# Reworked hand-over from routing to the expert loop: per-tile first-block gather, transposes and split, one-shot load of block counts, engine warm-up, earlier weight and pad transfers

A Trainium2 kernel in raw Bass, reviewed for correctness before it was run.

## The reference

~~~python
import numpy as np
import jax
import jax.numpy as jnp
def _softmax(x, axis=-1):
    return jax.nn.softmax(x, axis=axis)
def _gelu(x):
    return jax.nn.gelu(x, approximate=True)
def _silu(x):
    return jax.nn.silu(x)
def _sigmoid(x):
    return jax.nn.sigmoid(x)
def _layernorm(x, axis=-1, eps=1e-05):
    m = jnp.mean(x, axis=axis, keepdims=True)
    v = jnp.var(x, axis=axis, keepdims=True)
    return (x - m) / jnp.sqrt(v + eps)
def _scatter_add(tgt, idx, src, axis=0):
    return tgt.at[idx].add(src)
def _segment_sum(src, seg, n):
    return jax.ops.segment_sum(src, seg, n)
kernel_name = 'mk_adaln_d1_jaxref_r4_f38356'
def setup_inputs(seed: int=0):
    np.random.seed(seed)
    _w = jnp.asarray
    def _L0_attn_setup():
        import jax, jax.numpy as jnp
        import numpy as np
        HEADS = 16
        DIM_HEAD = 64
        SCALE = DIM_HEAD ** (-0.5)
        key = jax.random.key(seed)
        k1, k2, k3 = jax.random.split(key, 3)
        B, N, D = (4, 1024, 256)
        inner = HEADS * DIM_HEAD
        x = jax.random.normal(k1, (B, N, D), dtype=jnp.float32)
        w_qkv = jax.random.normal(k2, (D, 3 * inner), dtype=jnp.float32) * D ** (-0.5)
        w_out = jax.random.normal(k3, (inner, D), dtype=jnp.float32) * inner ** (-0.5)
        b_out = jnp.zeros((D,), dtype=jnp.float32)
        return {'x': x, 'w_qkv': w_qkv, 'w_out': w_out, 'b_out': b_out}
    _L0_attn_in = _L0_attn_setup()
    def _L0_ffn_setup():
        import jax, jax.numpy as jnp
        import numpy as np
        B, S, F, E, K = (4, 256, 256, 8, 2)
        H = 4 * F
        key = jax.random.key(seed)
        ks = jax.random.split(key, 7)
        def xavier(k, shape):
            fan_in, fan_out = (shape[-2], shape[-1])
            scale = jnp.sqrt(6.0 / (fan_in + fan_out))
            return jax.random.uniform(k, shape, jnp.float32, -scale, scale)
        return {'x': jax.random.normal(ks[0], (B, S, F), jnp.float32), 'Wg': xavier(ks[1], (F, E)), 'bg': jnp.zeros((E,), jnp.float32), 'W1': xavier(ks[2], (E, F, H)), 'b1': jnp.zeros((E, H), jnp.float32), 'W2': xavier(ks[3], (E, H, F)), 'b2': jnp.zeros((E, F), jnp.float32)}
    _L0_ffn_in = _L0_ffn_setup()
    _L0_c = _w((lambda *s: np.random.randn(*s).astype(np.float32) * 0.05)(1, 256))
    _L0_wmod = _w((lambda *s: np.random.randn(*s).astype(np.float32) * 0.05)(256, 6 * 256) * 256 ** (-0.5))
    _d = {'L0_attn_x': _L0_attn_in['x'], 'L0_attn_w_qkv': _L0_attn_in['w_qkv'], 'L0_attn_w_out': _L0_attn_in['w_out'], 'L0_attn_b_out': _L0_attn_in['b_out'], 'L0_ffn_Wg': _L0_ffn_in['Wg'], 'L0_ffn_bg': _L0_ffn_in['bg'], 'L0_ffn_W1': _L0_ffn_in['W1'], 'L0_ffn_b1': _L0_ffn_in['b1'], 'L0_ffn_W2': _L0_ffn_in['W2'], 'L0_ffn_b2': _L0_ffn_in['b2'], 'L0_c': _L0_c, 'L0_wmod': _L0_wmod}
    _x0 = _d['L0_attn_x']
    _d['L0_attn_x'] = jax.random.normal(jax.random.fold_in(jax.random.key(seed), 1), (1, 4096, 256), dtype=_x0.dtype)
    del _x0
    return _d
def reference(L0_attn_x, L0_attn_w_qkv, L0_attn_w_out, L0_attn_b_out, L0_ffn_Wg, L0_ffn_bg, L0_ffn_W1, L0_ffn_b1, L0_ffn_W2, L0_ffn_b2, L0_c, L0_wmod):
    def _L0_attn_ref(x, w_qkv, w_out, b_out):
        import jax, jax.numpy as jnp
        import numpy as np
        HEADS = 16
        DIM_HEAD = 64
        SCALE = DIM_HEAD ** (-0.5)
        B, N, D = x.shape
        inner = HEADS * DIM_HEAD
        qkv = x @ w_qkv
        q, k, v = jnp.split(qkv, 3, axis=-1)
        def to_heads(t):
            return t.reshape(B, N, HEADS, DIM_HEAD).transpose(0, 2, 1, 3)
        q, k, v = (to_heads(q), to_heads(k), to_heads(v))
        q = jax.nn.softmax(q * SCALE, axis=-1)
        k = jax.nn.softmax(k, axis=-2)
        context = jnp.einsum('bhnd,bhne->bhde', q, k)
        out = jnp.einsum('bhde,bhnd->bhne', context, v)
        out = out.transpose(0, 2, 1, 3).reshape(B, N, inner)
        return out @ w_out + b_out
    def _L0_ffn_ref(x, Wg, bg, W1, b1, W2, b2):
        import jax, jax.numpy as jnp
        import numpy as np
        B, S, F, E, K = (4, 256, 256, 8, 2)
        H = 4 * F
        gate_probs = jax.nn.softmax(x @ Wg + bg, axis=-1)
        k = K
        _, top_idx = jax.lax.top_k(gate_probs, k)
        expert_mask = jax.nn.one_hot(top_idx, gate_probs.shape[-1], dtype=gate_probs.dtype).sum(-2)
        selected = gate_probs * expert_mask
        selected = selected / (selected.sum(-1, keepdims=True) + 1e-08)
        h = jax.nn.gelu(jnp.einsum('bsf,efh->bseh', x, W1) + b1)
        expert_out = jnp.einsum('bseh,ehf->bsef', h, W2) + b2[None, None]
        return jnp.einsum('bsef,bse->bsf', expert_out, selected)
    x = L0_attn_x
    mod = (_silu(L0_c) @ L0_wmod).reshape(L0_c.shape[0], 6, 1, -1)
    sa, ca, ga, sb, cb, gb = (mod[:, 0], mod[:, 1], mod[:, 2], mod[:, 3], mod[:, 4], mod[:, 5])
    ga = (2 * (ga >= 0) - 1) * jnp.maximum(jnp.abs(ga), 0.25)
    gb = (2 * (gb >= 0) - 1) * jnp.maximum(jnp.abs(gb), 0.25)
    h = _layernorm(x, axis=-1) * (1 + ca) + sa
    x = x + ga * _L0_attn_ref(h, L0_attn_w_qkv, L0_attn_w_out, L0_attn_b_out)
    h = _layernorm(x, axis=-1) * (1 + cb) + sb
    x = x + gb * _L0_ffn_ref(h, L0_ffn_Wg, L0_ffn_bg, L0_ffn_W1, L0_ffn_b1, L0_ffn_W2, L0_ffn_b2)
    return x
_drawn_inputs = setup_inputs
def setup_inputs(seed=0):
    import zlib
    import numpy as np
    out = dict(_drawn_inputs(seed))
    spreads = {'L0_attn_b_out': (0.0, 0.32),
     'L0_ffn_bg': (0.0, 0.504),
     'L0_ffn_b1': (0.0, 0.512),
     'L0_ffn_b2': (0.0, 0.417)}
    factors = {}
    for name, (base, spread) in spreads.items():
        noise = np.random.default_rng([zlib.crc32(name.encode()), seed]).standard_normal(out[name].shape)
        drawn = base * np.exp(spread * noise) if base else spread * noise
        out[name] = jnp.asarray(drawn.astype(out[name].dtype))
    for name, factor in factors.items():
        out[name] = (out[name] * factor).astype(out[name].dtype)
    return out
~~~

## The kernel before

This version passed the check below.

Parts that the change does not touch are left out, as marked.

~~~python
from contextlib import ExitStack
import concourse.bass as bass
from concourse import mybir
F32 = mybir.dt.float32
F32R = mybir.dt.float32r
BF16 = mybir.dt.bfloat16
I32 = mybir.dt.int32
ALU = mybir.AluOpType
ACT = mybir.ActivationFunctionType
AX = mybir.AxisListType.X
P = 128
N = 4096
D = 256
C = D // P
HD = 1024
J = HD // P
DH = 64
TILES = N // P
ST = 4
SBN = TILES // ST
STOK = ST * P
E = 8
FH = 1024
M = FH // P
GT = 16
GROUPS = TILES // GT
PAIRS = TILES // 2
CH = 4
CHUNKS = TILES // CH
GCH = GT // CH
HB = 3
KR = 4
BT = 384
BI = BT // P
COLS = N // P
META = E + 2
ROW = D + META
MAXB = 128
UNITS = 5
EPS = 1e-5
SCALE = DH ** -0.5
BIG = 3.0e38
def bc(ap, axis, shape):
    return ap.unsqueeze(axis).to_broadcast(shape)
class Link:
    def __init__(self, eng, sem):
        self.eng, self.sem, self.base, self.n = eng, sem, 0, 0
    def link(self, ins):
        self.n += 1
        ins.then_inc(self.sem, 1)
        self.eng.wait_ge(self.sem, self.base + self.n)
    def link_apart(self, ins, turn):
        self.link(ins)
# ... lines 54 to 64 left out
def adaln_block(nc, x, w_qkv, w_out, b_out, Wg, bg, W1, b1, W2, b2, cvec, wmod, out):
    ctx = ExitStack()
    with ctx:
        def sb(name, shape, dt, stack=ctx, side=None):
            return stack.enter_context(nc.sbuf_tensor(name, shape, dt, side=side))
        def sem(name):
            return ctx.enter_context(nc.semaphore(name))
        ps = ctx.enter_context(nc.psum_tensor("ps", [P, 8, 512], F32))
# ... lines 73 to 88 left out
        wg_mod = sb("wg_mod", [P, C, E], F32)
        bg_bc = sb("bg_bc", [P, E], F32)
        b1_rows = sb("b1_rows", [E * M, P], F32)
        b1_col = sb("b1_col", [P, E, M], F32)
        c_rows = sb("c_rows", [C, P], F32)
        counts_f = sb("counts_f", [P, E], F32)
        counts = sb("counts", [P, E], I32)
        units = sb("units", [P, E], I32)
        parity = sb("parity", [P, E], I32)
        wide = sb("wide", [P, E], I32)
        narrow = sb("narrow", [P, E], I32)
        tick = sb("tick", [P, 1], F32)
        gid = sb("gid", [P, BI], I32)
        y_w = sb("y_w", [P, BI, E], F32)
        y_next = sb("y_next", [P, BI, E], F32)
        y_id = sb("y_id", [P, BI], I32)
        k_sum = sb("k_sum", [P, J], F32)
        k_rec = sb("k_rec", [P, J], F32)
        ab_stack = ExitStack()
        x_all = sb("x_all", [P, TILES, D], F32, ab_stack, "right")
# ... lines 109 to 201 left out
        xrows = nc.dram_tensor("xrows", [N + BT, ROW], F32).ap()
# ... lines 203 to 272 left out
        s_wgm = sem("s_wgm")
        s_gid = sem("s_gid")
        s_yid = sem("s_yid")
        s_counts = sem("s_counts")
        s_pad = sem("s_pad")
        s_b2 = sem("s_b2")
        s_w1raw = sem("s_w1raw")
        s_w2raw = sem("s_w2raw")
        s_whi = sem("s_whi")
        s_wlo = sem("s_wlo")
        s_wfree = sem("s_wfree")
        s_rows = sem("s_rows")
        s_meta = sem("s_meta")
        s_norm = sem("s_norm")
        s_bt = sem("s_bt")
        s_bfull = sem("s_bfull")
        s_blo = sem("s_blo")
        s_f1 = sem("s_f1")
        s_gelu = sem("s_gelu")
        s_hidhi = sem("s_hidhi")
        s_hid = sem("s_hid")
        s_f2 = sem("s_f2")
        s_y = sem("s_y")
        s_added = sem("s_added")
        s_done = sem("s_done")
        s_turn = sem("s_turn")
# ... lines 299 to 304 left out
        FOUR = 4
        ONE = 1
        THREE = 3
        DMA3 = 48
        CONSTS = 8
        IOTAS = 5
        KT, TR, CX = 4, 6, 7
        LN_OF = (0, 1, 1, 2, 2, 3, 3, 3)
        KN = SBN * J
        LAST = KN - J
        AT, IX, RT, LG = 0, 3, 4, 6
        AHEAD = 3
        RK0 = GT * E
        MA, MB, MG, MW = 4, 5, 4, 6
        XTB, Y0, Y2 = 4, 6, 3
        x_t = x.rearrange("a (t p) d -> p (a t) d", p=P)
        out_t = out[0:N, :].rearrange("(t p) d -> p t d", p=P)
        def xt_bank(s, c):
            return (TR, CX)[c] if s == 1 else 2 + c if s == 0 else c
        def three_terms(pairs):
            ops = [(a, b) for (ah, al), (bh, bl) in pairs for a, b in ((ah, bh), (ah, bl), (al, bh))]
            return [(a, b, i == 0, i == len(ops) - 1) for i, (a, b) in enumerate(ops)]
        def products(n):
            if n >= LAST + 2:
                return (n - 2,)
            if n == LAST + 1:
                return (n - 3, n - 2)
            return (n - 4, n - 3) if n >= 4 and n % 2 == 0 else ()
        def paired(m):
            return m < LAST
        def after(eng, sem_, count):
            if count > 0:
                eng.wait_ge(sem_, count)
        def block_numbers(eng):
            return [(eng.value_load(wide[0:1, e:e + 1], min_val=1, max_val=2),
                     eng.value_load(narrow[0:1, e:e + 1], min_val=1, max_val=N // P // 2)) for e in range(E)]
        def experts(numbers, body):
            for e in range(E):
                three, two = numbers[e]
                body(e, e % 2, three, two, e == E - 1)
        def block_counter(eng, name):
            reg = eng.alloc_register(name)
            eng.reg_mov(reg, 0)
            return reg
        def now(eng, reg):
            return eng.snap(reg, min_val=0, max_val=MAXB)
        block = ctx.enter_context(nc.Block())
        @block.sync
        def _(sp):
# ... lines 354 to 380 left out
            sp.wait_ge(s_al, KN)
            def load_weights(e):
                sp.dma_start(w1_raw[:, :, :], W1[e, :, :].rearrange("(c p) n -> p c n", p=P)).then_inc(s_w1raw, 16)
                sp.dma_start(w2_raw[:, :, :], W2[e, :, :].rearrange("(m p) n -> p m n", p=P)).then_inc(s_w2raw, 16)
# ... lines 385 to 388 left out
            def store_rows(c):
                sp.wait_ge(s_x1, (c + 1) * CH)
                sp.dma_start(xrows_t[:, c * CH:(c + 1) * CH, 0:D], x_all[:, c * CH:(c + 1) * CH, :]).then_inc(s_xr, 16)
            def store_weights(g):
                sp.wait_ge(s_wts, g + 1)
                sp.dma_start(xrows_t[:, g * GT:(g + 1) * GT, D:ROW], meta[:, g * GT:(g + 1) * GT, :]).then_inc(s_xr, 16)
            load_weights(0)
            sp.wait_ge(s_pad, 1)
            for i in range(BI):
                sp.dma_start(xrows[N + i * P:N + (i + 1) * P, :], pad[:, i, :]).then_inc(s_xr, 16)
            for c in range(CHUNKS):
                store_x1(c)
                store_rows(c)
                if c == GCH + 2:
                    store_weights(0)
            store_weights(1)
            sp.wait_ge(s_wlo, 1)
            load_weights(1)
            sp.wait_ge(s_idxr, 1)
            sp.dma_start(b2_bc[:, :, :].rearrange("p e d -> p (e d)"), b2.rearrange("e d -> (e d)").partition_broadcast(P)).then_inc(s_b2, 16)
            for e in range(2, E):
                sp.wait_ge(s_wfree, e - 1)
                load_weights(e)
            sp.wait_ge(s_done, 1)
        @block.gpsimd
        def _(pool):
            pool.memset(ident[:, :], 0.0).then_inc(s_pool, 1)
            pool.memset(before_bf[:, :], 1.0).then_inc(s_pool, 1)
            pool.wait_ge(s_pool, 2)
            pool.affine_select(out=ident[:, :], in_=ident[:, :], compare_op=ALU.not_equal, fill=1.0,
                               base=0, pattern=[[-1, P]], channel_multiplier=1).then_inc(s_const, 1)
            pool.affine_select(out=before_bf[:, :], in_=before_bf[:, :], compare_op=ALU.is_gt, fill=0.0,
                               base=0, pattern=[[1, P]], channel_multiplier=-1).then_inc(s_const, 1)
            pool.memset(ones_bf[:, :], 1.0).then_inc(s_const, 1)
            pool.memset(mean_w[:, :], 1.0 / D).then_inc(s_const, 1)
            pool.iota(lane[:, :], pattern=[[-1, E]], base=E, channel_multiplier=0,
                      allow_small_or_imprecise_dtypes=True).then_inc(s_const, 1)
            pool.iota(list_start[:, :], pattern=[[N, E]], base=0, channel_multiplier=0,
                      allow_small_or_imprecise_dtypes=True).then_inc(s_const, 1)
            pool.iota(list_next[:, :], pattern=[[N, E]], base=0, channel_multiplier=0,
                      allow_small_or_imprecise_dtypes=True).then_inc(s_const, 1)
            pool.memset(ctx_acc[:, :, :], 0.0).then_inc(s_const, 1)
            def w_low_k(c):
                pool.wait_ge(s_whqk, 2 * C + c + 1)
                pool.tensor_tensor(wqk_lo[:, c, HD:2 * HD], wqk_raw[:, c, HD:2 * HD], wqk_hi[:, c, HD:2 * HD].bitcast(F32), ALU.subtract).then_inc(s_wlk, 1)
            for c in range(C):
                w_low_k(c)
            def h_lo(s, c):
                pool.wait_ge(s_hhi, s * C + (c + 1))
                pool.tensor_tensor(h_q[:, s % HB, 1, c, :], h_all[:, c, s * STOK:(s + 1) * STOK], h_q[:, s % HB, 0, c, :].bitcast(F32), ALU.subtract).then_inc(s_hlo, 1)
            def q_norm(s, i):
                pool.wait_ge(s_qr, s * ST + (i + 1))
# ... lines 441 to 454 left out
            pool.iota(token_of[:, :], pattern=[[P, TILES]], base=-N, channel_multiplier=1,
                      allow_small_or_imprecise_dtypes=True).then_inc(s_iota, 1)
            pool.iota(iota_lo[:, :], pattern=[[1, P]], base=0, channel_multiplier=0,
                      allow_small_or_imprecise_dtypes=True).then_inc(s_iota, 1)
            pool.iota(iota_neg[:, :], pattern=[[-1, P]], base=0, channel_multiplier=0,
                      allow_small_or_imprecise_dtypes=True).then_inc(s_iota, 1)
            pool.iota(iota_hi[:, :], pattern=[[1, E * COLS]], base=0, channel_multiplier=0,
                      allow_small_or_imprecise_dtypes=True).then_inc(s_iota, 1)
            pool.iota(pad_row[:, :].rearrange("p (a b) -> p a b", b=BI), pattern=[[0, E * COLS // BI + 1], [P, BI]], base=0,
                      channel_multiplier=1, allow_small_or_imprecise_dtypes=True).then_inc(s_iota, 1)
            pool.wait_ge(s_whi, 2)
            pool.tensor_tensor(w1_lo[0][:, :, :], w1_raw[:, :, :], w1_hi[0][:, :, :].bitcast(F32), ALU.subtract)
            pool.wait_ge(s_whi, 4)
            pool.tensor_tensor(w2_lo[0][:, :, :], w2_raw[:, :, :], w2_hi[0][:, :, :].bitcast(F32), ALU.subtract).then_inc(s_wlo, 1)
            for c in range(CHUNKS):
                pool.wait_ge(s_xo[c], 16)
            pool.wait_ge(s_counts, 1)
            for i in range(BI):
                pool.dma_start(out[N + i * P:N + (i + 1) * P, :], pad[:, i, 0:D]).then_inc(s_added, 16)
            g = block_counter(pool, "g_pool")
            def gather(col, n):
                pool.wait_ge(s_meta, n + ONE)
                pool.wait_ge(s_bt, n + ONE)
                pool.sem_inc(s_turn_pool, 1)
                pool.tensor_copy(gid[:, :], ids[:, bass.ds(col, BI)]).then_inc(s_gid, 1)
                pool.wait_ge(s_gid, n + 1)
                pool.sem_inc(s_turn_pool, 1)
                for i in range(BI):
                    pool.indirect_dma_start(listed[:, i, :], None, xrows[:, :],
                                            bass.IndirectOffsetOnAxis(ap=gid[:, i:i + 1], axis=0)).then_inc(s_rows, 16)
            def scatter(col, gv, size):
                pool.wait_ge(s_added, now(pool, u) * 16 + DMA3)
                pool.sem_inc(s_turn_pool, 1)
                pool.tensor_copy(y_id[:, 0:size], ids[:, bass.ds(col, size)]).then_inc(s_yid, 1)
                pool.wait_ge(s_yid, gv + 1)
                for i in range(size):
                    pool.wait_ge(s_y, gv * 3 + (i + 1 + THREE))
                    pool.sem_inc(s_turn_pool, 1)
                    pool.indirect_dma_start(out[:, :], bass.IndirectOffsetOnAxis(ap=y_id[:, i:i + 1], axis=0),
                                            y[:, i if size == 3 else BI + i, :], None, compute_op=ALU.add).then_inc(s_added, 16)
                pool.reg_add(u, u, size)
            pool.wait_ge(s_xr, 16 * (BI + CHUNKS + GROUPS))
            pool.wait_ge(s_idxr, 1)
            gather(0, 0)
            gather(BI, 1)
            numbers = block_numbers(pool)
            at = pool.alloc_register("at_pool")
            u = block_counter(pool, "u_pool")
            to = pool.alloc_register("to_pool")
            def expert(e, par, three, two, last):
                nb = three + two
                pool.reg_mov(to, e * COLS)
                def ahead(j):
                    over = j // nb
                    col = e * COLS + 2 * j + three
                    if last:
                        pool.reg_mov(at, col * (1 - over))
# ... lines 512 to 514 left out
                with pool.Fori(0, three) as b:
                    gv = now(pool, g)
                    gather(ahead(b + 2), gv + 2)
                    scatter(pool.snap(to, min_val=0, max_val=E * COLS - 3), gv, 3)
                    pool.reg_add(to, to, 3)
                    pool.reg_add(g, g, 1)
                with pool.Fori(0, two) as b:
                    gv = now(pool, g)
                    gather(ahead(three + b + 2), gv + 2)
                    scatter(pool.snap(to, min_val=0, max_val=E * COLS - 2), gv, 2)
                    pool.reg_add(to, to, 2)
                    pool.reg_add(g, g, 1)
            experts(numbers, expert)
            pool.wait_ge(s_added, now(pool, u) * 16 + DMA3)
            pool.wait_ge(s_rows, now(pool, g) * 48 + 2 * DMA3)
            pool.sem_inc(s_done, 1)
        @block.scalar
        def _(act):
            act.sem_inc(s_gelu, FOUR)
            def h_hi(s, c):
                act.wait_ge(s_xt, s * C + (c + 1))
                if c == 0 and s >= HB:
                    act.wait_ge(s_kt, (s - HB + 1) * J)
                    after(act, s_hlo, (s - HB) * C)
                bank = xt_bank(s, c)
                hi = act.activation(h_q[:, s % HB, 0, c, :], ps[:, bank, :], ACT.Identity, bias=modc[:, 0, c:c + 1],
                                    scale=modc[:, 1, c:c + 1])
                if s == 0:
                    hi.then_inc(s_hhi, 1)
                    return
                act.activation(h_all[:, c, s * STOK:(s + 1) * STOK], ps[:, bank, :], ACT.Identity, bias=modc[:, 0, c:c + 1],
                               scale=modc[:, 1, c:c + 1]).then_inc(s_hhi, 1)
            def norm_x(s, tiles=range(ST)):
                if 0 in tiles:
# ... lines 549 to 555 left out
            def q_e(s, i):
                act.wait_ge(s_qs, s * ST + (i + 1))
                act.activation(q_exp[:, i % 2, :], q_exp[:, i % 2, :], ACT.Exp, scale=SCALE).then_inc(s_qe, 1)
            def k_ev(n):
                act.wait_ge(s_kT, n + 1)
                after(act, s_ctx, n - KR + 1)
                act.activation(k_tok[:, n % KR, :, :].rearrange("p t e -> p (t e)"), ps[:, TR, :], ACT.Copy).then_inc(s_kev, 1)
            def k_e(n):
                s, j = divmod(n, J)
                act.wait_ge(s_nm, n + 1)
                after(act, s_kT, n - 1)
                act.activation(k_exp[:, n % 2, :], ps[:, KT + n % 2, :], ACT.Exp, bias=k_new[:, s % 2, j:j + 1]).then_inc(s_ke, 1)
                after(act, s_acc, n - 2 * J + 1)
                act.activation(k_alpha[:, s % 2, j:j + 1], k_new[:, 1 - s % 2, j:j + 1], ACT.Exp, scale=-1.0,
                               bias=k_new[:, s % 2, j:j + 1]).then_inc(s_al, 1)
            act.wait_ge(s_cTc, 1)
            act.activation(silu_t[:, :], silu_c[:, :], ACT.Exp, scale=-1.0).then_inc(s_silu_e, 1)
            def w_high(half, c):
                col = slice(half * 512, (half + 1) * 512)
# ... lines 575 to 634 left out
            def lo_hot(c):
# ... lines 636 to 638 left out
                for k in range(2):
                    for i in range(CH):
                        act.activation(at_lo[:, cc, k, i, :], iota_lo[:, :], ACT.Abs, bias=spot_lo[:, g, k, cc * CH + i:cc * CH + i + 1]).then_inc(s_abs, 1)
                act.wait_ge(s_abs, (c + 1) * 2 * CH)
                one = at_lo[:, cc, :, :, :].rearrange("p k i c -> p (k i c)")
                act.activation(one, one.bitcast(F32), ACT.Relu, scale=-1.0, bias=1.0).then_inc(s_loA, 1)
            act.wait_ge(s_const, CONSTS)
            act.wait_ge(s_iota, IOTAS)
            for q in range(PAIRS):
# ... lines 648 to 655 left out
                    soft(0)
                if q == 14:
                    lo_hot(0)
            lo_hot(1)
            lo_hot(2)
            lo_hot(3)
            soft(1)
            for c in range(GCH, CHUNKS):
                lo_hot(c)
            act.wait_ge(s_counts, 1)
            g = block_counter(act, "g_act")
            def block_full(n):
                act.wait_ge(s_bt, n + 1 + ONE)
                for c in range(C):
                    act.activation(xT_full[:, c, :], ps[:, XTB + c, 0:BT], ACT.Identity,
                                   bias=modc[:, 2, c:c + 1], scale=modc[:, 3, c:c + 1]).then_inc(s_bfull, 1)
            block_full(0)
            numbers = block_numbers(act)
            w = block_counter(act, "w_act")
            def expert(e, par, three, two, last):
                def rows_block(size, parts):
                    T = size * P
                    gv = now(act, g)
                    if parts:
                        act.wait_ge(s_wlo, now(act, w) + ONE)
                        act.sem_inc(s_turn_act, 1)
                        act.wait_ge(s_w1raw, (e + 2) * 16)
                        w_part(1 - par, 0)
# ... lines 684 to 693 left out
                    if parts:
                        act.wait_ge(s_w2raw, (e + 2) * 16)
                        w_part(1 - par, 2)
                        w_part(1 - par, 3)
                        act.reg_add(w, w, 1)
                    block_full(gv + 1)
                    act.reg_add(g, g, 1)
                with act.Fori(0, three) as b:
                    rows_block(3, not last)
                with act.Fori(0, two) as b:
                    rows_block(2, False)
            experts(numbers, expert)
        @block.vector
        def _(dve):
            chain = Link(dve, s_dve)
            link = chain.link
            dve.sem_inc(s_y, THREE)
            dve.sem_inc(s_hid, FOUR)
            dve.sem_inc(s_meta, ONE)
            def first_root(r, v, i):
                link(dve.tensor_scalar(i, v.bitcast(I32), 1, None, ALU.logical_shift_right))
                link(dve.tensor_scalar(r.bitcast(I32), i, -1.0, float(0x5f3759df), ALU.mult, ALU.add))
            def better_root(r, v, t):
                link(dve.tensor_tensor(t, r, r, ALU.mult))
# ... lines 718 to 747 left out
            def q_a(s, i):
# ... lines 749 to 754 left out
                dve.tensor_tensor(q_exp[:, i % 2, :].rearrange("p (h d) -> p h d", d=DH), q,
                                  bc(q_max[:, i % 2, :], 2, [P, 2 * J, DH]), ALU.subtract).then_inc(s_qs, 1)
            def q_b(s, i):
                dve.wait_ge(s_qe, s * ST + (i + 1))
                link(dve.tensor_reduce(q_sum[:, i % 2, :], q_exp[:, i % 2, :].rearrange("p (h d) -> p h d", d=DH), AX, ALU.add))
                dve.reciprocal(q_rec[:, i % 2, :], q_sum[:, i % 2, :]).then_inc(s_qr, 1)
            def w_low(n):
                dve.wait_ge(s_whqk, n + 1)
                col = slice((n // C) * 512, (n // C + 1) * 512)
                dve.tensor_tensor(wqk_lo[:, n % C, col], wqk_raw[:, n % C, col], wqk_hi[:, n % C, col].bitcast(F32), ALU.subtract).then_inc(s_wlqk, 1)
            def h_0(c):
                dve.wait_ge(s_hhi, c + 1)
                link(dve.tensor_scalar(h_all[:, c, 0:STOK], ps[:, xt_bank(0, c), :], modc[:, 1, c:c + 1], modc[:, 0, c:c + 1], ALU.mult, ALU.add))
                dve.tensor_tensor(h_q[:, 0, 1, c, :], h_all[:, c, 0:STOK], h_q[:, 0, 0, c, :].bitcast(F32), ALU.subtract).then_inc(s_hlo0, 1)
            dve.wait_ge(s_cT, 1)
            dve.tensor_copy(b1_col[:, :, :].rearrange("p e m -> p (e m)"), ps[:, 0, 64:128])
# ... lines 771 to 782 left out
            link(dve.tensor_copy(modc[:, 0:2, :].rearrange("p k c -> p (k c)"), ps[:, MA, 0:2 * C]))
            dve.tensor_scalar(modc[:, 1, :], modc[:, 1, :], 1.0, None, ALU.add).then_inc(s_modr, 1)
            w_low(2)
            w_low(3)
# ... lines 787 to 794 left out
            dve.wait_ge(s_mod, 2)
            dve.tensor_copy(modc[:, 2:4, :].rearrange("p k c -> p (k c)"), ps[:, MB, 0:2 * C]).then_inc(s_modc, 1)
            q_a(0, 2)
            q_b(0, 1)
            dve.wait_ge(s_const, CONSTS)
            def gate_mod():
                dve.wait_ge(s_modc, 1)
                link(dve.tensor_scalar(modc[:, 3, :], modc[:, 3, :], 1.0, None, ALU.add))
                dve.tensor_copy(shift_b[:, :, :], bc(modc[:, 2, :], 2, [P, C, P]))
                dve.wait_ge(s_small, 48)
                dve.tensor_tensor(wg_mod[:, :, :], wg_raw[:, :, :], bc(modc[:, 3, :], 2, [P, C, E]), ALU.mult).then_inc(s_wgm, 1)
            def gate_size():
                dve.wait_ge(s_modg, 1)
# ... lines 808 to 894 left out
            dve.wait_ge(s_wgm, 1)
            dve.tensor_tensor(wg_mod[:, :, :], wg_mod[:, :, :], bc(ps[:, MW, E:2 * E], 1, [P, C, E]), ALU.subtract).then_inc(s_bgr, 1)
            dve.wait_ge(s_bgr, 1)
            dve.wait_ge(s_fold, 1)
            dve.tensor_tensor(fold[:, :, :], ps[:, 4:6, 0:D], bc(gates[:, 0, :], 1, [P, C, D]), ALU.mult).then_inc(s_foldr, 1)
            dve.memset(pad[:, :, :], 0.0).then_inc(s_pad, 1)
            dve.memset(chosen_bf[:, :, GT:GT + 1, :], 0.0)
            def stats(q):
# ... lines 903 to 923 left out
            shape = [P, GT, E]
            def scale(g):
                r = slice(g * GT, (g + 1) * GT)
                dve.wait_ge(s_lg, (g + 1) * GT // 2)
# ... lines 928 to 930 left out
                link(dve.tensor_reduce(red[:, :], logit[:, :, :], AX, ALU.max))
                dve.tensor_tensor(logit[:, :, :], logit[:, :, :], bc(red[:, :], 2, shape), ALU.subtract).then_inc(s_lgs, 1)
                dve.wait_ge(s_lgs, g + 1)
            def first(g):
# ... lines 935 to 955 left out
            def place(g):
# ... lines 957 to 964 left out
                link(dve.tensor_copy(spot_hi[:, g, :, :], spot_c[:, :, :]))
                dve.scalar_tensor_tensor(spot_lo[:, g, :, :], spot_hi[:, g, :, :], float(P), spot_k[:, :, :], ALU.mult, ALU.subtract).then_inc(s_lohi, 1)
                dve.wait_ge(s_lohi, g + 1)
            def count_blocks():
                link(dve.tensor_tensor(counts_f[:, :], list_next[:, :], list_start[:, :], ALU.subtract))
                link(dve.tensor_scalar(counts_f[:, :], counts_f[:, :], float(P - 1), None, ALU.add))
# ... lines 971 to 977 left out
                link(dve.scalar_tensor_tensor(units[:, :], wide[:, :], -3.0, units[:, :], ALU.mult, ALU.add))
                dve.tensor_scalar(narrow[:, :], units[:, :], 1, None, ALU.arith_shift_right).then_inc(s_counts, 1)
            def hi_hot(c):
                g, cc = divmod(c, GCH)
# ... lines 982 to 987 left out
            dve.wait_ge(s_bo, TILES)
            dve.wait_ge(s_const, CONSTS)
            dve.wait_ge(s_iota, IOTAS)
            for q in range(PAIRS):
# ... lines 992 to 1010 left out
            root(1)
            scale(1)
            first(1)
            second(1)
            hi_hot(2)
            place(1)
            hi_hot(3)
            hi_hot(4)
            weigh(1)
            for c in range(GCH + 1, CHUNKS):
                hi_hot(c)
            count_blocks()
            dve.tensor_scalar(ids[:, E * COLS:E * COLS + BI - 1], pad_row[:, E * COLS:E * COLS + BI - 1], float(N), None, ALU.add)
            dve.wait_ge(s_idx, CHUNKS)
            link(dve.scalar_tensor_tensor(pad_t[:, :], ps[:, IX, 0:E * COLS], 0.0, pad_row[:, 0:E * COLS], ALU.is_ge, ALU.mult))
            dve.scalar_tensor_tensor(ids[:, 0:E * COLS], ps[:, IX, 0:E * COLS], float(N), pad_t[:, :], ALU.add, ALU.add).then_inc(s_idxr, 1)
            dve.wait_ge(s_b2, 16)
            g = block_counter(dve, "g_dve")
            chain.enter(dve.alloc_register("dve_chain"))
            def block_parts(n):
                for c in range(C):
                    dve.wait_ge(s_bfull, n * C + (c + 1))
                    link(dve.tensor_copy(xT_hi[:, c, :], xT_full[:, c, :]))
                    last = dve.tensor_tensor(xT_lo[:, c, :], xT_full[:, c, :], xT_hi[:, c, :].bitcast(F32), ALU.subtract)
                last.then_inc(s_blo, 1)
            def normalize(i):
                return dve.tensor_scalar(listed[:, i, 0:D], listed[:, i, 0:D], listed[:, i, D + E:D + E + 1],
                                         listed[:, i, D + E + 1:D + E + 2], ALU.mult, ALU.add)
            def take(n):
                dve.wait_ge(s_rows, n * 48 + 48)
                dve.tensor_copy(y_next[:, :, :], listed[:, :, D:D + E]).then_inc(s_meta, 1)
                normalize(0)
                normalize(1).then_inc(s_norm, 1)
            def take_third():
                normalize(2).then_inc(s_norm, 1)
            take(0)
            take_third()
            block_parts(0)
            chain.end()
            numbers = block_numbers(dve)
            w = block_counter(dve, "w_dve")
            u = block_counter(dve, "u_dve")
            wide_u = block_counter(dve, "wide_u_dve")
            narrow_u = block_counter(dve, "narrow_u_dve")
            def expert(e, par, three, two, last_expert):
                def w_low_part(n):
                    dve.wait_ge(s_whi, now(dve, w) * 4 + (n + 1 + FOUR))
                    if n < 2:
                        return dve.tensor_tensor(w1_lo[1 - par][:, n, :], w1_raw[:, n, :], w1_hi[1 - par][:, n, :].bitcast(F32), ALU.subtract)
                    m = slice((n - 2) * 4, (n - 2) * 4 + 4)
                    return dve.tensor_tensor(w2_lo[1 - par][:, m, :], w2_raw[:, m, :], w2_hi[1 - par][:, m, :].bitcast(F32), ALU.subtract)
                def rows_block(size, parts):
                    T = size * P
                    chain.begin()
                    gv = now(dve, g)
                    dve.wait_ge(s_meta, gv + (1 + ONE))
                    dve.wait_ge(s_y, gv * 3 + THREE)
                    link(dve.tensor_copy(y_w[:, :, :], y_next[:, :, :]))
# ... lines 1069 to 1071 left out
                    for k in range(M // 2):
# ... lines 1073 to 1077 left out
                        m = slice(2 * k, 2 * k + 2)
                        dve.tensor_tensor(hid_lo[:, m, 0:T], hid[:, m, 0:T], hid_hi[:, m, 0:T].bitcast(F32), ALU.subtract).then_inc(s_hid, 1)
                    if parts:
                        w_low_part(2)
                    block_parts(gv + 1)
                    dve.wait_ge(s_added, now(dve, wide_u if size == 3 else narrow_u) * 16 + DMA3)
                    def rows_out(i):
                        dve.wait_ge(s_f2, gv * 3 + (i + 1 + THREE))
                        bank = Y2 if i == 2 else Y0 + i
                        slot = i if size == 3 else BI + i
                        link(dve.tensor_tensor(y[:, slot, :], ps[:, bank, 0:D], b2_bc[:, e, :], ALU.add))
                        dve.scalar_tensor_tensor(y[:, slot, :], y[:, slot, :], y_w[:, i, e:e + 1], gates[:, 1, :], ALU.mult, ALU.mult).then_inc(s_y, 1 if i < size - 1 else BI - i)
                    rows_out(0)
                    if parts:
                        w_low_part(3).then_inc(s_wlo, 1)
                        dve.reg_add(w, w, 1)
                    for i in range(1, size):
                        rows_out(i)
                    chain.end()
                    dve.reg_add(g, g, 1)
                    dve.reg_add(u, u, size)
                    dve.reg_mov(wide_u if size == 3 else narrow_u, u)
                with dve.Fori(0, three) as b:
                    rows_block(3, not last_expert)
                if not last_expert:
                    dve.memset(tick[:, :], 0.0).then_inc(s_wfree, 1)
                with dve.Fori(0, two) as b:
                    rows_block(2, False)
            experts(numbers, expert)
        @block.tensor
        def _(pe):
            pe.sem_inc(s_f2, THREE)
            pe.sem_inc(s_bt, ONE)
            pe.wait_ge(s_const, 1)
            pe.wait_ge(s_c, 32)
            pe.transpose(ps[:, 0, 0:C], c_rows[:, :], ident[0:C, 0:C])
            pe.transpose(ps[:, 0, 64:64 + E * M], b1_rows[:, :], ident[0:E * M, 0:E * M]).then_inc(s_cT, 1)
            def modulation(bank, ks):
                for n, k in enumerate(ks):
                    for c2 in range(C):
                        for c in range(C):
                            last = pe.matmul(ps[:, bank, n * C + c2:n * C + c2 + 1], wmod_sb[:, c, k * D + c2 * P:k * D + (c2 + 1) * P],
                                             silu_c[:, c:c + 1], start=c == 0, stop=c == C - 1)
                return last
            def x_T(s):
                pe.wait_ge(s_xn, s + 1)
# ... lines 1124 to 1234 left out
            for c in range(C):
                pe.matmul(ps[:, MW, 0:E], shift_b[:, c, :], wg_raw[:, c, :], start=c == 0, stop=c == C - 1)
            pe.wait_ge(s_const, 4)
            for c in range(C):
                last = pe.matmul(ps[:, MW, E:2 * E], mean_w[:, :], wg_mod[:, c, :], start=c == 0, stop=c == C - 1)
# ... lines 1240 to 1301 left out
                logits(q)
                if q == 12:
                    ranks(0)
            index(0)
            index(1)
            ranks(1)
            for c in range(2, CHUNKS):
                index(c)
            pe.wait_ge(s_counts, 1)
            g = block_counter(pe, "g_pe")
            def block_T(n):
                pe.wait_ge(s_norm, n * 2 + 1)
                for i in range(BI):
                    if i == 2:
                        pe.wait_ge(s_norm, n * 2 + 2)
                    for c in range(C):
                        last = pe.transpose(ps[:, XTB + c, i * P:(i + 1) * P], listed[:, i, c * P:(c + 1) * P], ident[:, :])
                last.then_inc(s_bt, 1)
            block_T(0)
            numbers = block_numbers(pe)
            w = block_counter(pe, "w_pe")
            def expert(e, par, three, two, last_expert):
                def first(gv, size):
                    T = size * P
                    pe.wait_ge(s_blo, gv + 1)
                    for m in range(M):
                        k = m // 2
                        if size == 3 and m in (4, 6):
                            pe.wait_ge(s_gelu, gv * 4 + (k - 1 + FOUR))
# ... lines 1331 to 1338 left out
                def second(gv, size, i, chunks):
# ... lines 1340 to 1348 left out
                    if M - 1 in chunks:
                        last.then_inc(s_f2, 1 if i < size - 1 else BI - i)
                pe.wait_ge(s_wlo, now(pe, w) + 1)
                pe.sem_inc(s_turn_pe, 1)
                most, end = range(0, M - 2), range(M - 2, M)
                with pe.Fori(0, three) as b:
# ... lines 1355 to 1364 left out
                    pe.reg_add(w, w, 1)
                with pe.Fori(0, two) as b:
                    gv = now(pe, g)
                    first(gv, 2)
                    second(gv, 2, 0, most)
                    block_T(gv + 1)
                    second(gv, 2, 1, most)
                    second(gv, 2, 0, end)
                    second(gv, 2, 1, end)
                    pe.reg_add(g, g, 1)
            experts(numbers, expert)
_INS = ['L0_attn_x', 'L0_attn_w_qkv', 'L0_attn_w_out', 'L0_attn_b_out', 'L0_ffn_Wg', 'L0_ffn_bg', 'L0_ffn_W1',
        'L0_ffn_b1', 'L0_ffn_W2', 'L0_ffn_b2', 'L0_c', 'L0_wmod']
def kernel(**inputs):
    import numpy as _np
    import concourse.bacc as _bacc
    from concourse import mybir as _mybir
    from concourse.bass_utils import run_bass_kernel_spmd as _run
    nc = _bacc.Bacc("TRN2", target_bir_lowering=False, num_devices=1)
    arrays, args = {}, []
    for name in _INS:
        a = _np.ascontiguousarray(inputs[name])
        arrays[f"in_{name}"] = a
        args.append(nc.dram_tensor(f"in_{name}", a.shape, _mybir.dt.from_np(a.dtype), kind="ExternalInput").ap())
    args.append(nc.dram_tensor("out", (N + BT, D), _mybir.dt.float32, kind="ExternalOutput").ap())
# ... lines 1390 to 1393 left out
~~~

## The change

The change shortens the gap between routing and the first expert block. The first six index columns are published ahead of the rest, and block 0 is gathered, normalized, transposed and split one 128-row tile at a time through separate PSUM banks. All sixteen block counts are loaded by one register load per engine. Expert 1's weights and the pad rows move earlier, while a dummy gelu and idle matmuls keep the activation table and the tensor clock warm.

~~~diff
--- before.py
+++ after.py
@@ -94,10 +94,11 @@
         counts_f = sb("counts_f", [P, E], F32)
         counts = sb("counts", [P, E], I32)
         units = sb("units", [P, E], I32)
         parity = sb("parity", [P, E], I32)
-        wide = sb("wide", [P, E], I32)
-        narrow = sb("narrow", [P, E], I32)
+        plan = sb("plan", [P, 2 * E], I32)
+        wide, narrow = plan[:, 0:E], plan[:, E:2 * E]
+        warm = sb("warm", [P, 1], F32)
         tick = sb("tick", [P, 1], F32)
         gid = sb("gid", [P, BI], I32)
         y_w = sb("y_w", [P, BI, E], F32)
         y_next = sb("y_next", [P, BI, E], F32)
@@ -281,8 +282,9 @@
         s_whi = sem("s_whi")
         s_wlo = sem("s_wlo")
         s_wfree = sem("s_wfree")
         s_rows = sem("s_rows")
+        s_row0 = [sem(f"s_row0_{i}") for i in range(BI)]
         s_meta = sem("s_meta")
         s_norm = sem("s_norm")
         s_bt = sem("s_bt")
         s_bfull = sem("s_bfull")
@@ -316,8 +318,9 @@
         AHEAD = 3
         RK0 = GT * E
         MA, MB, MG, MW = 4, 5, 4, 6
         XTB, Y0, Y2 = 4, 6, 3
+        XT0 = (4, 6, 0)
         x_t = x.rearrange("a (t p) d -> p (a t) d", p=P)
         out_t = out[0:N, :].rearrange("(t p) d -> p t d", p=P)
         def xt_bank(s, c):
             return (TR, CX)[c] if s == 1 else 2 + c if s == 0 else c
@@ -334,14 +337,16 @@
             return m < LAST
         def after(eng, sem_, count):
             if count > 0:
                 eng.wait_ge(sem_, count)
-        def block_numbers(eng):
-            return [(eng.value_load(wide[0:1, e:e + 1], min_val=1, max_val=2),
-                     eng.value_load(narrow[0:1, e:e + 1], min_val=1, max_val=N // P // 2)) for e in range(E)]
-        def experts(numbers, body):
+        def block_numbers(eng, name):
+            regs = [eng.alloc_register(f"plan{i}_{name}") for i in range(2 * E)]
+            eng.reg_load(regs, plan[0:1, :])
+            return regs
+        def experts(eng, regs, body):
             for e in range(E):
-                three, two = numbers[e]
+                three = eng.snap(regs[e], min_val=1, max_val=2)
+                two = eng.snap(regs[E + e], min_val=1, max_val=N // P // 2)
                 body(e, e % 2, three, two, e == E - 1)
         def block_counter(eng, name):
             reg = eng.alloc_register(name)
             eng.reg_mov(reg, 0)
@@ -398,14 +403,17 @@
                 sp.dma_start(xrows[N + i * P:N + (i + 1) * P, :], pad[:, i, :]).then_inc(s_xr, 16)
             for c in range(CHUNKS):
                 store_x1(c)
                 store_rows(c)
+                if c == GCH + 1:
+                    sp.wait_ge(s_wlo, 1)
+                    load_weights(1)
                 if c == GCH + 2:
                     store_weights(0)
             store_weights(1)
-            sp.wait_ge(s_wlo, 1)
-            load_weights(1)
-            sp.wait_ge(s_idxr, 1)
+            sp.wait_ge(s_idxr, 2)
+            for i in range(BI):
+                sp.wait_ge(s_row0[i], 16)
             sp.dma_start(b2_bc[:, :, :].rearrange("p e d -> p (e d)"), b2.rearrange("e d -> (e d)").partition_broadcast(P)).then_inc(s_b2, 16)
             for e in range(2, E):
                 sp.wait_ge(s_wfree, e - 1)
                 load_weights(e)
@@ -465,20 +473,33 @@
             pool.wait_ge(s_whi, 2)
             pool.tensor_tensor(w1_lo[0][:, :, :], w1_raw[:, :, :], w1_hi[0][:, :, :].bitcast(F32), ALU.subtract)
             pool.wait_ge(s_whi, 4)
             pool.tensor_tensor(w2_lo[0][:, :, :], w2_raw[:, :, :], w2_hi[0][:, :, :].bitcast(F32), ALU.subtract).then_inc(s_wlo, 1)
+            pool.wait_ge(s_pad, 1)
+            for i in range(BI):
+                pool.dma_start(out[N + i * P:N + (i + 1) * P, :], pad[:, i, 0:D]).then_inc(s_added, 16)
             for c in range(CHUNKS):
                 pool.wait_ge(s_xo[c], 16)
+            pool.wait_ge(s_xr, 16 * (BI + CHUNKS + GROUPS))
+            pool.wait_ge(s_idxr, 1)
+            for i in range(BI):
+                pool.indirect_dma_start(listed[:, i, :], None, xrows[:, :],
+                                        bass.IndirectOffsetOnAxis(ap=ids[:, i:i + 1], axis=0)).then_inc(s_row0[i], 16)
             pool.wait_ge(s_counts, 1)
+            numbers = block_numbers(pool, "pool")
+            pool.wait_ge(s_meta, 1 + ONE)
+            pool.wait_ge(s_bt, BI)
             for i in range(BI):
-                pool.dma_start(out[N + i * P:N + (i + 1) * P, :], pad[:, i, 0:D]).then_inc(s_added, 16)
+                pool.indirect_dma_start(listed[:, i, :], None, xrows[:, :],
+                                        bass.IndirectOffsetOnAxis(ap=ids[:, BI + i:BI + i + 1], axis=0)).then_inc(s_rows, 16)
+            pool.wait_ge(s_idxr, 2)
             g = block_counter(pool, "g_pool")
             def gather(col, n):
                 pool.wait_ge(s_meta, n + ONE)
-                pool.wait_ge(s_bt, n + ONE)
+                pool.wait_ge(s_bt, n + BI - 1)
                 pool.sem_inc(s_turn_pool, 1)
                 pool.tensor_copy(gid[:, :], ids[:, bass.ds(col, BI)]).then_inc(s_gid, 1)
-                pool.wait_ge(s_gid, n + 1)
+                pool.wait_ge(s_gid, n - 1)
                 pool.sem_inc(s_turn_pool, 1)
                 for i in range(BI):
                     pool.indirect_dma_start(listed[:, i, :], None, xrows[:, :],
                                             bass.IndirectOffsetOnAxis(ap=gid[:, i:i + 1], axis=0)).then_inc(s_rows, 16)
@@ -492,13 +513,8 @@
                     pool.sem_inc(s_turn_pool, 1)
                     pool.indirect_dma_start(out[:, :], bass.IndirectOffsetOnAxis(ap=y_id[:, i:i + 1], axis=0),
                                             y[:, i if size == 3 else BI + i, :], None, compute_op=ALU.add).then_inc(s_added, 16)
                 pool.reg_add(u, u, size)
-            pool.wait_ge(s_xr, 16 * (BI + CHUNKS + GROUPS))
-            pool.wait_ge(s_idxr, 1)
-            gather(0, 0)
-            gather(BI, 1)
-            numbers = block_numbers(pool)
             at = pool.alloc_register("at_pool")
             u = block_counter(pool, "u_pool")
             to = pool.alloc_register("to_pool")
             def expert(e, par, three, two, last):
@@ -523,11 +539,11 @@
                     gather(ahead(three + b + 2), gv + 2)
                     scatter(pool.snap(to, min_val=0, max_val=E * COLS - 2), gv, 2)
                     pool.reg_add(to, to, 2)
                     pool.reg_add(g, g, 1)
-            experts(numbers, expert)
+            experts(pool, numbers, expert)
             pool.wait_ge(s_added, now(pool, u) * 16 + DMA3)
-            pool.wait_ge(s_rows, now(pool, g) * 48 + 2 * DMA3)
+            pool.wait_ge(s_rows, now(pool, g) * 48 + DMA3)
             pool.sem_inc(s_done, 1)
         @block.scalar
         def _(act):
             act.sem_inc(s_gelu, FOUR)
@@ -661,17 +677,23 @@
             lo_hot(3)
             soft(1)
             for c in range(GCH, CHUNKS):
                 lo_hot(c)
+            act.wait_ge(s_const, CONSTS)
+            act.activation(warm[:, :], mean_w[:, 0:1], ACT.Gelu_apprx_tanh)
             act.wait_ge(s_counts, 1)
+            numbers = block_numbers(act, "act")
             g = block_counter(act, "g_act")
             def block_full(n):
-                act.wait_ge(s_bt, n + 1 + ONE)
+                act.wait_ge(s_bt, n + BI)
                 for c in range(C):
                     act.activation(xT_full[:, c, :], ps[:, XTB + c, 0:BT], ACT.Identity,
                                    bias=modc[:, 2, c:c + 1], scale=modc[:, 3, c:c + 1]).then_inc(s_bfull, 1)
-            block_full(0)
-            numbers = block_numbers(act)
+            for i in range(BI):
+                act.wait_ge(s_bt, i + 1)
+                for c in range(C):
+                    act.activation(xT_full[:, c, i * P:(i + 1) * P], ps[:, XT0[i] + c, 0:P], ACT.Identity,
+                                   bias=modc[:, 2, c:c + 1], scale=modc[:, 3, c:c + 1]).then_inc(s_bfull, 1)
             w = block_counter(act, "w_act")
             def expert(e, par, three, two, last):
                 def rows_block(size, parts):
                     T = size * P
@@ -701,9 +723,9 @@
                 with act.Fori(0, three) as b:
                     rows_block(3, not last)
                 with act.Fori(0, two) as b:
                     rows_block(2, False)
-            experts(numbers, expert)
+            experts(act, numbers, expert)
         @block.vector
         def _(dve):
             chain = Link(dve, s_dve)
             link = chain.link
@@ -1018,37 +1040,47 @@
             hi_hot(4)
             weigh(1)
             for c in range(GCH + 1, CHUNKS):
                 hi_hot(c)
-            count_blocks()
             dve.tensor_scalar(ids[:, E * COLS:E * COLS + BI - 1], pad_row[:, E * COLS:E * COLS + BI - 1], float(N), None, ALU.add)
             dve.wait_ge(s_idx, CHUNKS)
-            link(dve.scalar_tensor_tensor(pad_t[:, :], ps[:, IX, 0:E * COLS], 0.0, pad_row[:, 0:E * COLS], ALU.is_ge, ALU.mult))
-            dve.scalar_tensor_tensor(ids[:, 0:E * COLS], ps[:, IX, 0:E * COLS], float(N), pad_t[:, :], ALU.add, ALU.add).then_inc(s_idxr, 1)
-            dve.wait_ge(s_b2, 16)
+            for cols in (slice(0, 2 * BI), slice(2 * BI, E * COLS)):
+                link(dve.scalar_tensor_tensor(pad_t[:, cols], ps[:, IX, cols], 0.0, pad_row[:, cols], ALU.is_ge, ALU.mult))
+                dve.scalar_tensor_tensor(ids[:, cols], ps[:, IX, cols], float(N), pad_t[:, cols], ALU.add, ALU.add).then_inc(s_idxr, 1)
+            count_blocks()
+            dve.wait_ge(s_counts, 1)
+            numbers = block_numbers(dve, "dve")
             g = block_counter(dve, "g_dve")
             chain.enter(dve.alloc_register("dve_chain"))
             def block_parts(n):
                 for c in range(C):
-                    dve.wait_ge(s_bfull, n * C + (c + 1))
+                    dve.wait_ge(s_bfull, n * C + ((BI - 1) * C + c + 1))
                     link(dve.tensor_copy(xT_hi[:, c, :], xT_full[:, c, :]))
                     last = dve.tensor_tensor(xT_lo[:, c, :], xT_full[:, c, :], xT_hi[:, c, :].bitcast(F32), ALU.subtract)
                 last.then_inc(s_blo, 1)
             def normalize(i):
                 return dve.tensor_scalar(listed[:, i, 0:D], listed[:, i, 0:D], listed[:, i, D + E:D + E + 1],
                                          listed[:, i, D + E + 1:D + E + 2], ALU.mult, ALU.add)
             def take(n):
-                dve.wait_ge(s_rows, n * 48 + 48)
+                dve.wait_ge(s_rows, n * 48)
                 dve.tensor_copy(y_next[:, :, :], listed[:, :, D:D + E]).then_inc(s_meta, 1)
                 normalize(0)
                 normalize(1).then_inc(s_norm, 1)
             def take_third():
                 normalize(2).then_inc(s_norm, 1)
-            take(0)
-            take_third()
-            block_parts(0)
+            for i in range(BI):
+                dve.wait_ge(s_row0[i], 16)
+                normalize(i).then_inc(s_norm, 1)
+            dve.tensor_copy(y_next[:, :, :], listed[:, :, D:D + E]).then_inc(s_meta, 1)
+            for i in range(BI):
+                r = slice(i * P, (i + 1) * P)
+                for c in range(C):
+                    dve.wait_ge(s_bfull, i * C + (c + 1))
+                    link(dve.tensor_copy(xT_hi[:, c, r], xT_full[:, c, r]))
+                    last = dve.tensor_tensor(xT_lo[:, c, r], xT_full[:, c, r], xT_hi[:, c, r].bitcast(F32), ALU.subtract)
+            last.then_inc(s_blo, 1)
             chain.end()
-            numbers = block_numbers(dve)
+            dve.wait_ge(s_b2, 16)
             w = block_counter(dve, "w_dve")
             u = block_counter(dve, "u_dve")
             wide_u = block_counter(dve, "wide_u_dve")
             narrow_u = block_counter(dve, "narrow_u_dve")
@@ -1102,13 +1134,12 @@
                 if not last_expert:
                     dve.memset(tick[:, :], 0.0).then_inc(s_wfree, 1)
                 with dve.Fori(0, two) as b:
                     rows_block(2, False)
-            experts(numbers, expert)
+            experts(dve, numbers, expert)
         @block.tensor
         def _(pe):
             pe.sem_inc(s_f2, THREE)
-            pe.sem_inc(s_bt, ONE)
             pe.wait_ge(s_const, 1)
             pe.wait_ge(s_c, 32)
             pe.transpose(ps[:, 0, 0:C], c_rows[:, :], ident[0:C, 0:C])
             pe.transpose(ps[:, 0, 64:64 + E * M], b1_rows[:, :], ident[0:E * M, 0:E * M]).then_inc(s_cT, 1)
@@ -1307,19 +1338,28 @@
             ranks(1)
             for c in range(2, CHUNKS):
                 index(c)
             pe.wait_ge(s_counts, 1)
+            numbers = block_numbers(pe, "pe")
             g = block_counter(pe, "g_pe")
             def block_T(n):
-                pe.wait_ge(s_norm, n * 2 + 1)
+                pe.wait_ge(s_norm, n * 2 + (BI - 1))
                 for i in range(BI):
                     if i == 2:
-                        pe.wait_ge(s_norm, n * 2 + 2)
+                        pe.wait_ge(s_norm, n * 2 + BI)
                     for c in range(C):
                         last = pe.transpose(ps[:, XTB + c, i * P:(i + 1) * P], listed[:, i, c * P:(c + 1) * P], ident[:, :])
                 last.then_inc(s_bt, 1)
-            block_T(0)
-            numbers = block_numbers(pe)
+            def idle_products(count):
+                for _ in range(count):
+                    pe.matmul(ps[:, 2, 0:P], mean_w[:, :], ident[:, :], start=True, stop=True)
+            idle_products(16)
+            for i in range(BI):
+                pe.wait_ge(s_norm, i + 1)
+                for c in range(C):
+                    last = pe.transpose(ps[:, XT0[i] + c, 0:P], listed[:, i, c * P:(c + 1) * P], ident[:, :])
+                last.then_inc(s_bt, 1)
+                idle_products((4, 4, 8)[i])
             w = block_counter(pe, "w_pe")
             def expert(e, par, three, two, last_expert):
                 def first(gv, size):
                     T = size * P
@@ -1371,9 +1411,9 @@
                     second(gv, 2, 1, most)
                     second(gv, 2, 0, end)
                     second(gv, 2, 1, end)
                     pe.reg_add(g, g, 1)
-            experts(numbers, expert)
+            experts(pe, numbers, expert)
 _INS = ['L0_attn_x', 'L0_attn_w_qkv', 'L0_attn_w_out', 'L0_attn_b_out', 'L0_ffn_Wg', 'L0_ffn_bg', 'L0_ffn_W1',
         'L0_ffn_b1', 'L0_ffn_W2', 'L0_ffn_b2', 'L0_c', 'L0_wmod']
 def kernel(**inputs):
     import numpy as _np
~~~

## The check

The check is the build for the chip, then a run in the instruction-level simulator with its race detector on. The run must end, and the outputs must be finite and agree with the reference within bounds. The ways it can end:

A. it passes
B. a data race: two accesses to the same memory (SBUF, PSUM or DRAM) that nothing orders, a PSUM bank conflict among them
C. a semaphore race: a wait that different increments can meet, or an increment or clear that is not ordered with a wait and can change what the wait sees
D. deadlock or hang: instructions wait on each other for ever, whether the build finds the cycle, the simulator stops, or the run times out
E. NaN or inf turns up in an output or on the way
F. wrong values: finite, but they differ from the reference by more than the check allows
G. a read of memory that was never written or still holds another tile's data, or an access out of bounds
H. the build refuses the kernel: no space, an operand or instruction that the hardware rules do not allow, or a check of the builder such as low-precision accumulation
I. the chip stops the program with an error

## The review, before the run

**Semaphore offsets.** Block 0 now contributes different counts to several semaphores, so every later wait on one of those has to shift.

- `s_bt`: the pre-increment is gone and block 0 adds 3, so block n≥1 ends at n+3. `block_full` waits `n + BI`, which matches. `gather(n)` needs block n-1, which is n+2 = `n + BI - 1`. Safe.
- `s_norm`: block 0 adds 3 and each later block adds 2. The first two tiles of block n are at 2n+2 and the third at 2n+3. These equal `n * 2 + (BI - 1)` and `n * 2 + BI`. Safe.
- `s_bfull`: block 0 adds 6, so block n≥1, part c, is 6+2(n-1)+c+1. That equals `n * C + ((BI - 1) * C + c + 1)`. Safe.
- `s_rows`: block 0 moved to `s_row0`, so block n lands at 48n. `take` waits `n * 48`, and the final wait is g·48+48. Safe.
- `s_gid`: the first `gather` call has n=2 and produces 1, which is `n - 1`. Safe.
- `s_meta`: 1 preset plus 1 for block 0, as before. `s_blo` still gains 1 for block 0.

**`listed`.** Each row-0 DMA has its own semaphore, and DVE waits `s_row0[i]` before `normalize(i)`. PE waits `s_norm` i+1 before the transpose. Block 1 overwrites the buffer only after `s_meta` reaches 2 (the `y_next` copy) and `s_bt` reaches 3 (all transposes). The `gather` call with n=2 needs `take(1)` and `block_T(1)`, both past block 1's landing.

**`ids`.** Columns 0 to 5 are covered by the first `s_idxr` increment, and the two static gathers use only those columns. The dynamic `ids[:, bass.ds(col, BI)]` read comes after `pool.wait_ge(s_idxr, 2)`. The second-half write touches disjoint columns.

**PSUM.** Row-0 transposes go to banks 4/5, 6/7 and 0/1, and idle matmuls to bank 2. ACT therefore never reads a bank that PE is writing. PE has passed `s_counts`, so DVE's routing reads, including bank 3, have finished. Index work implies that ACT's earlier hot-vector work has finished. `first` reuses banks 0 to 2 only after `s_blo`, which follows ACT's evacuation. Y banks 6/7 come later still, and `block_T(1)` follows `first` in the loop shown.

**Deadlock.** SP now waits `s_wlo` at chunk 5. The Pool subtraction that signals it precedes Pool's `s_xo` and `s_xr` waits, so no cycle appears. Row-0 gathers are issued before Pool waits for `s_counts`. DVE produces `s_counts` before it waits for rows. `s_b2` needs only `s_idxr` 2 and the three row semaphores, all reachable before DVE waits for it.

**Weights, pad and `out`.** `load_weights(1)` still waits for both low parts of expert 0. Pad stores now wait `s_pad`. They add 48 to `s_added`, and both the scatter and the `y` writer still wait `DMA3`.

**Counts.** `plan` is complete at `s_counts`, and all four engines, DVE included, wait for it before `reg_load`. The order `regs[e]`, `regs[E + e]` matches wide then narrow. The sixteen-register form of `reg_load` is an assumption about the builder.

**Numerics and uninitialised reads.** All 384 columns of `xT_full`, `xT_hi` and `xT_lo` are filled tile by tile, and `y_next` is copied after all three tiles land. Warm-up results are never read, and both operands are constants set in the Pool preamble.

**Least trusted place.** Aliasing in the SBUF layout, which is not shown. `listed` is now filled after the first `s_idxr`, while DVE still reads `pad_row` and `pad_t`. `b2_bc` is filled while `count_blocks` may still read `list_next`. If those share bytes, a race appears. `mean_w` must also outlive the routing phase. The declarations shown and the added second-`s_idxr` and `s_row0` waits suggest that this overlap was considered. Register and SBUF growth is small.

Chances: A 66%, B 11%, C 3%, D 5%, E 1%, F 3%, G 3%, H 7%, I 1%.

Forecast: A

## The result

The version passed the check. It also gave the right result on a Trainium2 chip.

## Why

The risk in this change was arithmetic. Block 0 no longer produces the same semaphore counts as later blocks, so each loop wait on a semaphore whose block 0 count changed had to move by the right amount. The run ended with matching values, and the counts agree line by line.

**`s_bt`.** `pe.sem_inc(s_bt, ONE)` is gone and block 0 now adds three, so block n≥1 ends at n+3. ACT waits `n + BI`. Pool's `gather(n)` waits `pool.wait_ge(s_bt, n + BI - 1)`, which means block n-1 has been transposed. Keeping the old `n + ONE` there would have let the gather for n=2 go at 3, before `block_T(1)` had read `listed`.

**`s_norm` and `s_bfull`.** Block 0 adds 3 and 6, later blocks 2 and 2. For block 1 the two-tile wait is `n * 2 + (BI - 1)` = 4, while 3+1 increments have come. The first part's wait is 2+4+1 = 7, while 6+1 have come. With the old `n * C + (c + 1)`, block 1 would have waited for 3. Block 0 alone had already met that, so DVE could have split a stale `xT_full`.

**`s_rows`, `s_gid`, `s_meta`.** Block 0 lands on `s_row0`, so `take(n)` waits `n * 48`. The first `gather` call has n=2 and produces `s_gid` 1, which is `n - 1`. An unshifted `s_rows` wait would have asked for 48 too many and an unshifted `s_gid` wait for 2 too many, and either would have stopped the run.

**One semaphore per row DMA.** DVE starts on each tile alone with `dve.wait_ge(s_row0[i], 16)`. The DMA page of the Trainium skill says that two DMAs in flight on one semaphore can fill each other's counts. On one shared semaphore, waits of 16 and 32 would therefore not have proved that tiles 0 and 1 were there. Later blocks may share `s_rows`, because only the full 48 is awaited and the next gather needs `s_meta` first.

**`listed` between blocks 0 and 1.** The static gather of block 1 waits `s_meta` at 2 (the preset plus the block 0 `y_next` copy) and `s_bt` at 3 (all transposes). Both readers of block 0 are then done.

**PSUM.** `XT0 = (4, 6, 0)` gives each tile its own pair of banks, and `idle_products` writes bank 2. PE can therefore write the next tile or idle products while ACT evacuates the previous tile. Packing all three tiles into banks 4 and 5, as `block_T` does, while signalling each tile separately could have put PE writes and ACT reads in one bank at once. The banks are free for the loop once `pe.wait_ge(s_blo, gv + 1)` passes, because DVE raises `s_blo` only after all six evacuations.

**Counts.** `count_blocks()` now sits directly before DVE's own load. `dve.wait_ge(s_counts, 1)` orders the load behind the write of `narrow`. Without it, a register load of `plan` would have followed a write by the same engine with nothing between.

**SP's earlier wait.** In SP's code `sp.wait_ge(s_wlo, 1)` comes after the chunk 5 stores. In Pool's code the `w2_lo` subtraction that raises `s_wlo` comes before Pool's waits on `s_xo` and `s_xr`. Had that subtraction come after them, SP and Pool would have waited for each other.

The evidence does not settle how SBUF is laid out, so why `b2_bc` also waits for the three row semaphores is open. The dropped `s_turn_pool` increments cannot be judged either, though nothing hung. No variant with a line removed was run; each slip above is reasoning and was not run. Whether the change saves time is not shown.

## On a chip

This version gave the right result on a Trainium2 chip, so what remains open is whether that holds over many runs, and whether the idle matmuls and the early gelu bring any gain. By the tensor-engine page of the Trainium skill the array's clock follows a free-running activity window, so the effect of the idle matmuls can vary from run to run; no timing is shown.

## The review in hindsight

The forecast was right. The step that decided it was the re-count of each semaphore after block 0 changed its contribution, for example "6+2(n-1)+c+1", compared with the new wait expressions. The `listed` hand-over and the separate banks closed the two likely races.

The place named as least trusted, SBUF aliasing, could not be checked from the printed declarations, and the run with the race detector on reported nothing. The sixteen-register `reg_load` was rightly marked as an assumption; the build accepted it.

Three small flaws remain. "`first` reuses banks 0 to 2" rests on lines that are left out; the argument needs that `first` begins with its `s_blo` wait, which is printed, and that the wide loop calls `first` before it writes those banks, which is left out. For the same reason "`block_T(1)` follows `first` in the loop shown" does not hold as written: the loop shown is the narrow one, and block 1 is transposed in the wide one. The review also did not mention that the two old `gather` calls raised `s_turn_pool` and that their static replacement does not. No printed line waits on that semaphore, so this did no harm that the run shows.

## What to carry to other kernels

When the first trip of a pipeline is peeled and signals at a finer grain, write each semaphore's total after trip 0 and after trip n, then compare every wait in every engine with it. An offset that is too low can let a consumer read stale data; one that is too high can stop the run. If a consumer acts on single DMAs of a group, give each DMA its own semaphore, and if it reads single tiles in PSUM while PE goes on writing the next, give each tile its own bank.
